# A change to a kernel

A Trainium2 kernel in raw Bass. Each change is traced through the code before it is run; then its result is given, and at the end why.

## The inputs

From the reference program:

~~~python
kernel_name = 'mk_gps_d2_gnn_r16_015d8a'
~~~

The reference program's inputs, by name, type and shape:

~~~text
x: float32 [6250, 256]
src: int32 [100000]
dst: int32 [100000]
edge_weight: float32 [100000]
L0_gnn_W1: float32 [256, 512]
L0_gnn_b1: float32 [512]
L0_gnn_W2: float32 [512, 256]
L0_gnn_b2: float32 [256]
L0_mix_Wq: float32 [256, 256]
L0_mix_Wk: float32 [256, 256]
L0_mix_Wv: float32 [256, 256]
L0_mix_Wm: float32 [256, 256]
L0_mix_W1: float32 [512, 512]
L0_mix_W2: float32 [512, 256]
L0_mix_g1: float32 [256]
L0_mix_b1: float32 [256]
L0_mix_g2: float32 [256]
L0_mix_b2: float32 [256]
L0_ffn_router_w: float32 [32, 256]
L0_ffn_router_b: float32 [32]
L0_ffn_W1: float32 [32, 256, 64]
L0_ffn_b1: float32 [32, 64]
L0_ffn_W2: float32 [32, 64, 256]
L0_ffn_b2: float32 [32, 256]
L1_gnn_weight: float32 [256, 256]
L1_mix_Wq: float32 [4, 256, 256]
L1_mix_Wk: float32 [4, 256, 256]
L1_mix_Wv: float32 [4, 256, 256]
L1_mix_Wo: float32 [4, 256, 256]
L1_mix_bo: float32 [4, 256]
L1_mix_ln1_g: float32 [4, 256]
L1_mix_ln1_b: float32 [4, 256]
L1_mix_W1: float32 [4, 256, 1024]
L1_mix_b1: float32 [4, 1024]
L1_mix_W2: float32 [4, 1024, 256]
L1_mix_b2: float32 [4, 256]
L1_mix_ln2_g: float32 [4, 256]
L1_mix_ln2_b: float32 [4, 256]
L1_ffn_router_w1: float32 [256, 128]
L1_ffn_router_b1: float32 [128]
L1_ffn_router_w2: float32 [128, 6]
L1_ffn_router_b2: float32 [6]
L1_ffn_expert_w1: float32 [6, 256, 256]
L1_ffn_expert_b1: float32 [6, 256]
L1_ffn_expert_w2: float32 [6, 256, 256]
L1_ffn_expert_b2: float32 [6, 256]
L1_ffn_expert_w3: float32 [6, 256, 256]
L1_ffn_expert_b3: float32 [6, 256]
~~~

## The kernel

This version passes the check below. Parts that the changes do not touch are left out, as marked.

~~~python
from contextlib import ExitStack
import concourse.bass as bass
from concourse import mybir
from concourse.alu_op_type import AluOpType as ALU
F32 = mybir.dt.float32
BF16 = mybir.dt.bfloat16
I32 = mybir.dt.int32
U32 = mybir.dt.uint32
ACT = mybir.ActivationFunctionType
AX = mybir.AxisListType
N, D, E = 6250, 256, 100000
T = 125
NT = N // T
CH = 2 * T
NC = N // CH
NP = (NC + 1) // 2
P = 128
EM = E // P
EC = EM + 1
LAST = E - P * EM
STRIP = 14
# ... lines 22 to 24 left out
NG = (E + NT * (GR - 1)) // GR
NS = 2 * NG
# ... lines 27 to 34 left out
ROUND = 12582912.0
GUESS = 0x5F3759DF
MASKED = 1e30
SECOND = 1024.0
PADDING = 1 << 24
HIGH = (SECOND / 2 - 0.5, 1.0 / SECOND)
# ... lines 41 to 81 left out
NX = (2 * N + NEXP1 * (TILE - 1)) // TILE
# ... lines 83 to 85 left out
XRING = 4
# ... lines 87 to 100 left out
class Steps:
    def __init__(self, sem, names, total=NC, base=0):
        self.sem, self.count, self.made = sem, {}, base
# ... lines 104 to 137 left out
class Stages:
    def __init__(self, sem, engine):
        self.sem, self.base, self.names, self.ahead = sem, {}, {}, {}
        self.phase, self.next, self.begun = None, 0, 0
        at = 0
# ... lines 143 to 149 left out
    def done(self, phase, stage, i, s=1):
        names, early = self.names[phase], self.ahead[phase]
        if stage in early:
            if first(i):
                return self.sem, self.base[phase] + 2 * early.index(stage) + s + 1
            i = i - 1
        at = self.base[phase] + 2 * len(early) + 2 * names.index(stage) + s + 1
        return self.sem, i * (2 * len(names)) + at
    def add(self, phase, stage, slots, s=None):
# ... lines 159 to 167 left out
        if stage not in early and len(slots) == 1:
# ... lines 169 to 171 left out
        assert names[self.next // 2] == stage and (self.next % 2 if s else not self.next % 2), stage
        self.next += n
        if stage not in early and len(slots) == 1 and set(names[self.next // 2:]) <= set(early):
# ... lines 175 to 178 left out
    def all(self, phase):
        return self.sem, self.base[phase]
class Transfers:
    def __init__(self, sems, phases):
        self.sems, self.phases = sems, phases
    def done(self, phase, i, s):
        before = self.phases.index(phase) * (NP - s)
        return self.sems[s], 16 * i + 16 * (before + 1)
# ... lines 187 to 219 left out
def first(i):
    return isinstance(i, int) and i == 0
def build(nc, a, out):
    ctx = ExitStack()
    with ctx:
        def sb(name, shape, dt=F32):
            return ctx.enter_context(nc.sbuf_tensor("sb_" + name, shape, dt))
# ... lines 227 to 233 left out
        sorted_d = [dram(f"sorted{e}", [128 * NS, 2]) for e in range(2)]
# ... lines 235 to 237 left out
        free_all = sb("FREE", [128, NT * (D + 1)])
        SUM = [x[0:T, :].rearrange("p (t n) -> p t n", n=D + 1) for x in (state_all, free_all)]
# ... lines 240 to 246 stand in the diff
        rows = sb("rows", [128, RING, D + 1])
        onehot = work["TM"][:, :, :].rearrange("p s n -> p (s n)")[:, 0:RING * T].rearrange("p (u n) -> p u n", n=T)
        srec = sb("srec", [128, NS, 2])
        row_of = sb("row_of", [128, NS])
        gblk = sb("gblk", [1, 2, NG], I32)
        order = sb("order", [1, NT], I32)
        rest = sb("rest", [128, 320])
# ... lines 254 to 258 left out
        iota_b = sb("iota_b", [P, NT])
# ... lines 260 to 283 left out
        col_at, at = {}, 0
# ... lines 285 to 309 left out
        PSUMS = bank[6:8]
# ... lines 311 to 322 left out
        w1_up, w1_down = part(W1, 0, 2, 1024), part(W1, 2048, 8, D)
        w0_up, w0_down = part(free_all, 0, 2, NEXP * HEXP), part(free_all, 4096, 16, D)
        KSB, rowC = W1[0:T, 3584:3840], W1[0:T, 3840:4096]
        KD, CN, CNT = (HT[:, 0, 2 * n:2 * n + 2, 0:128] for n in range(3))
        select = W1[0:NEXP, 0:1024].bitcast(BF16)
        OHT = W1[0:NEXP, 1024:1024 + 2 * CH].rearrange("p (s n) -> p s n", s=2)
        OHM = W1[0:NEXP, 1536:1536 + CH].bitcast(BF16).rearrange("p (s n) -> p s n", s=2)
        bexp0 = W1[0:NEXP, 2048:2048 + D]
        flat = [HT[:, s, :, :].rearrange("p b n -> p (b n)") for s in range(2)]
        ZA = [x.rearrange("p (s t n) -> p s t n", s=2, t=2) for x in
              (VT[:, :, :, :, :].rearrange("p s t k n -> p (s t k n)"), flat[1][0:T, 0:4 * (D + 2)])]
# ... lines 334 to 338 left out
        w1_exp = [W1[:, 0:512 * NEXP1].rearrange("p (e k n) -> p e k n", e=NEXP1, k=2)] + [
            free_all[:, 512 * NEXP1 * m:512 * NEXP1 * (m + 1)].rearrange("p (e k n) -> p e k n", e=NEXP1, k=2)
            for m in range(2)]
        bexp1 = free_all[:, 1024 * NEXP1:1024 * NEXP1 + D * NEXP1].rearrange("p (e n) -> p e n", e=NEXP1)
        w1_rh, w1_router = part(W0, 512, 2, 128), part(W0, 768, 1, NEXP1)
        spare, taken = srec[:, :, :].rearrange("p t c -> p (t c)"), [0]
        def carve(n, of=128):
            taken[0] += n
            assert taken[0] <= 2 * NS
# ... lines 348 to 364 left out
        pad_rows = carve(NEXP1, 1).bitcast(I32)
# ... lines 366 to 368 left out
        exp_of, in_of = (carve(NX, 1).bitcast(I32) for _ in range(2))
# ... lines 370 to 372 left out
        due_of = carve(XRING * NX, 1).bitcast(I32).rearrange("p (q t) -> p q t", q=XRING)
# ... lines 374 to 384 left out
        def xs(n, w=1):
            return free_all[:, n * EC:(n + w) * EC]
        src_i, dst_i, ew = xs(0).bitcast(I32), xs(1).bitcast(I32), xs(2)
        pos = [xs(3).bitcast(U32), free_all[:, 8192:8192 + EC].bitcast(U32)]
        rec = [xs(4, 2), free_all[:, 8192 + EC:8192 + 3 * EC]]
        assert 7 * EC <= 8192
# ... lines 391 to 396 stand in the diff
        def strip(n, w=STRIP + 1):
            at = 8 * EC + 3 * NG + 7 * NT + 128 + NT * (STRIP + 1) * n
# ... lines 399 to 455 left out
        sort_step = sem("sort_step")
# ... lines 457 to 460 left out
        def all_scattered(e):
            return [(scattered[e][h], 16 * ((EC - h + FLYING - 1) // FLYING)) for h in range(FLYING)]
# ... lines 463 to 471 left out
        degree_step = sem("degree_step")
        def wait(engine, mark):
            engine.wait_ge(*mark)
        def hold(engine):
            engine.nop(nofuse=True)
# ... lines 477 to 493 left out
        def enter_c1(engine):
# ... lines 495 to 501 left out
            engine.wait_ge(row_free, RING + 2 * NS)
# ... lines 503 to 511 left out
                         "A1": ["scaled", "normed", "turned", "turned_out", "mixed", "masked", "times_w", "ready",
                                "cleared"]}
# ... lines 514 to 526 stand in the diff
        FIRST_FIELDS = FIRST_COUNTED + 4
        FIRST_GROUPED = FIRST_FIELDS + 9
        FIRST_BASED = FIRST_GROUPED + 2
# ... lines 530 to 541 stand in the diff
            if c == (FIRST_COLUMNS, 0)[e]:
                return PLACED_AT[e]
# ... lines 544 to 546 left out
        def _(sp):
# ... lines 548 to 557 left out
            for dst, source in edges:
                sp.dma_start(dst[0:LAST, EM:EC], source[P * EM:E].rearrange("(p c) -> p c", c=1))\
# ... lines 560 to 572 left out
            def load_a0(i, slots):
                for s in slots:
                    if not first(i):
                        wait(sp, dve_done.done("A0", "z", i - 1, s))
                    sp.dma_start(XC[s], tiles(a["x"])[:, bass.ds(4 * i + 2 * s, 2), :])\
                        .then_inc(x_loaded.sems[s], 16)
            def store_a0(i, slots):
                for s in slots:
                    wait(sp, dve_done.done("A0", "z", i, s))
                    sp.dma_start(tiles(xn0_d)[:, bass.ds(4 * i + 2 * s, 2), :], ZT[s])\
                        .then_inc(z_stored.sems[s], 16)
                for s in slots:
                    wait(sp, act_done.done("A0", "zT", i, s))
                    sp.dma_start(xT_d[bass.ds(2 * i + s, 1), :, :].rearrange("u p (k n) -> p (u k) n", k=2), FT[s])\
                        .then_inc(f_stored.sems[s], 16)
                for s in slots:
                    wait(sp, dve_done.done("A0", "q", i, s))
                    sp.dma_start(tiles(q0_d)[:, bass.ds(4 * i + 2 * s, 2), :], QT[s])\
# ... lines 591 to 597 left out
            def load_b0(i, slots):
                for s in slots:
                    if not first(i):
                        wait(sp, pe_done.done("B0", "qT", i - 1, s))
                    sp.dma_start(QT[s], tiles(q0_d)[:, bass.ds(4 * i + 2 * s, 2), :])\
                        .then_inc(q_loaded.sems[s], 16)
                for s in slots:
                    if not first(i):
                        wait(sp, pe_done.done("B0", "h1", i - 1, s))
                    sp.dma_start(FT[s], xT_d[bass.ds(2 * i + s, 1), :, :].rearrange("u p (k n) -> p (u k) n", k=2))\
# ... lines 608 to 631 left out
            sp.wait_ge(sort_step, PLACED_AT[0] + BLOCKS[0])
# ... lines 633 to 642 left out
            def store_c0(j, into, source, sems):
                for t, b in enumerate(blocks_of(j)):
                    sp.dma_start(tiles(into)[:, bass.ds(b, 1), :], source[j % 2][:, t:t + 1, :]).then_inc(sems[j % 2], 16)
# ... lines 646 to 663 left out
            for n in range(LAYERS):
# ... lines 665 to 680 left out
                def load_b1(i, slots, phase=f"B1.{n}"):
# ... lines 682 to 686 left out
                    if phase == f"B1.{LAYERS - 1}":
                        for s in slots:
                            if not first(i):
                                wait(sp, dve_done.done(phase, "xa", i - 1, s))
                            sp.dma_start(XC[s], tiles(x2_d)[:, bass.ds(4 * i + 2 * s, 2), :]).then_inc(x2_read.sems[s], 16)
# ... lines 692 to 733 left out
            def load_tile(t):
                at = sp.value_load(in_of[0:1, t:t + 1], min_val=0, max_val=NEXP1 * CAP_TILES - 1)
                sp.dma_start(XB[t % XRING].rearrange("p u n -> p (u n)").rearrange("p (t n) -> p t n", t=1),
                             by_tile(zs_d)[:, bass.ds(at, 1), :]).then_inc(tile_loaded[t % XRING], 16)
# ... lines 738 to 748 left out
        def _(pool):
# ... lines 750 to 784 left out
            def scatter(e, c):
                if columns_placed(e, c):
                    pool.wait_ge(sort_step, columns_placed(e, c))
# ... lines 788 to 794 left out
            def gather(e, table, t):
                pool.wait_ge(row_free, e * NS + t + 1)
# ... lines 797 to 801 left out
            def pause(n):
                if n:
                    pool.wait_ge(rested, n)
                nc.gpsimd.memset(rest[:], 0.0).then_inc(rested, 1)
# ... lines 806 to 828 left out
            pool.wait_ge(row_free, RING + NS)
            pool.dma_start(srec[:], sorted_d[1].rearrange("(p t) c -> p t c", p=128)).then_inc(srec_loaded[1], 16)
            wait(pool, c0_pe.end())
            nc.gpsimd.memset(free_all[0:T, :], 0.0).then_inc(sums_zeroed, 1)
# ... lines 833 to 848 left out
            for t in range(NX):
# ... lines 850 to 856 left out
                else:
                    before = [pool.value_load(due_of[0:1, slot, t:t + 1], min_val=32, max_val=32 * (NX // XRING + 1))
                              for slot in range(XRING)]
                    for slot in range(XRING):
                        pool.wait_ge(result_added[slot], before[slot])
# ... lines 862 to 868 left out
        def _(act):
# ... lines 870 to 924 left out
            def body_c0(j):
# ... lines 926 to 933 left out
                def turned(stage, into):
                    if 0 <= c < NC:
                        wait(act, c0_pe.done(stage, c))
                        move(into[c % 2], pfeat(PC[0])).then_inc(*c0_act.add(stage, c))
# ... lines 938 to 1031 left out
            def relu_tile(t, stage, into, source, m):
                wait(act, x_pe.done(stage, t))
# ... lines 1034 to 1036 left out
                ins.then_inc(*x_act.add(stage, t))
# ... lines 1038 to 1053 left out
        def _(dve):
            def self_wait(phase, stage, i, s=1):
                wait(dve, dve_done.done(phase, stage, i, s))
            def rsqrt(v, y, t, half_bits, mark):
                mark(1, nc.vector.tensor_scalar(y.bitcast(I32), v.bitcast(I32), 1, None, ALU.arith_shift_right))
                mark(2, nc.vector.tensor_scalar(v, v, -0.5, None, ALU.mult))
                mark(3, nc.vector.tensor_scalar(y.bitcast(I32), y.bitcast(I32), -1, half_bits, ALU.mult, ALU.add))
# ... lines 1061 to 1064 left out
            def norm(phase, i, slots, source, pre="", ready=None):
# ... lines 1066 to 1075 left out
                for s in slots:
                    self_wait(phase, pre + "stats", i, s)
                    for t in range(2):
                        if t == 0:
                            hold(dve)
# ... lines 1081 to 1089 left out
            def normed(s, dst, x, t):
                return nc.vector.tensor_scalar(dst[:, t, :], x[:, t, :], MV[:, s, t, 0:1], RY[:, s, t:t + 1],
                                               ALU.subtract, ALU.mult)
            def state(i, s):
                return XM[:, bass.ds(4 * i + 2 * s, 2), :]
            for x, pad in ((src_i, PADDING), (dst_i, PADDING), (ew, 0.0)):
                nc.vector.memset(x[:, EM:EC], pad).then_inc(edges_padded, 1)
# ... lines 1097 to 1105 left out
            def steps(count):
                count = [count]
                def step(ins):
                    ins.then_inc(sort_step, 1)
                    count[0] += 1
                    dve.wait_ge(sort_step, count[0])
                return step
# ... lines 1113 to 1115 left out
            def blocks_of_keys(step, key):
                step(nc.vector.tensor_copy(keyf, key))
                step(nc.vector.tensor_scalar(blk, keyf, float((T - 1) / 2), 1.0 / T, ALU.subtract, ALU.mult))
                step(nc.vector.tensor_scalar(blk, blk, ROUND, ROUND, ALU.add, ALU.subtract))
            def halves_of_blocks(step):
                step(nc.vector.tensor_scalar(half, blk, 0.5, 0.5, ALU.subtract, ALU.mult))
                step(nc.vector.tensor_scalar(half, half, ROUND, ROUND, ALU.add, ALU.subtract))
                step(nc.vector.scalar_tensor_tensor(odd, half, -2.0, blk, ALU.mult, ALU.add))
# ... lines 1124 to 1138 stand in the diff
                blocks_of_keys(step, src_i)
                nc.vector.scalar_tensor_tensor(f0, blk, float(-T), keyf, ALU.mult, ALU.add).then_inc(lanes_made, 1)
                dve.wait_ge(lanes_made, 1)
                halves_of_blocks(step)
                for k in range(NT // 2):
                    dve.wait_ge(sort_step, FIRST_READY - NT // 2 + max(k - 1, 0))
                    nc.vector.scalar_tensor_tensor((is_b, scan)[k % 2], half, iota_b[:, k:k + 1], step_of,
                                                   ALU.is_equal, ALU.mult, accum_out=packed[:, k:k + 1])\
                        .then_inc(sort_step, 1)
                dve.wait_ge(sort_step, FIRST_READY)
                step = steps(FIRST_READY)
                decode_counts(step)
                step(nc.vector.tensor_copy(scan, dst_i))
                step(nc.vector.scalar_tensor_tensor(f0, scan, 128.0, f0, ALU.mult, ALU.add))
                step(nc.vector.tensor_copy(f1, ew))
                step(nc.vector.memset(tmp, 0.0))
            def decode_counts(step):
                pairs_of = tot.rearrange("p (k u) -> p k u", u=2)
                first_of, second_of = (pairs_of[:, :, u:u + 1].rearrange("p k u -> p (k u)") for u in range(2))
                both_of = packed[:, 0:NT // 2]
# ... lines 1159 to 1171 stand in the diff
                own = strip_is[:, :, 1:STRIP + 1]
                lanes = iota_b[:].rearrange("p (b u) -> p b u", u=1).to_broadcast([P, NT, STRIP])
                for n in range(STRIPS):
                    columns = slice(STRIP * n, STRIP * (n + 1))
                    if n:
                        step(nc.vector.tensor_copy(strip_is[:, :, 0], strip_sums[:, :, STRIP]))
                    else:
                        step(nc.vector.tensor_scalar(strip_is[:, :, 0], base, -1.0, None, ALU.add))
                    step(nc.vector.tensor_tensor(own, blk[:, columns].rearrange("p (u c) -> p u c", u=1)
                                                 .to_broadcast([P, NT, STRIP]), lanes, ALU.is_equal))
                    step(nc.vector.tensor_tensor_scan(strip_sums.rearrange("p b c -> p (b c)"),
                                                      strip_keep.rearrange("p b c -> p (b c)"),
# ... lines 1184 to 1190 stand in the diff
                masks.append(strip_is.rearrange("p b c -> p (b c)")[:, 0:EC - FIRST_COLUMNS])
                counts = [x[:, columns] for x in (scan, lane)]
                done = {}
                def after(*marks):
                    dve.wait_ge(sort_step, max([FIRST_REST] + [done[x] for x in marks if x in done]))
                def mark(ins, *of):
                    ins.then_inc(sort_step, 1)
                    done[of] = FIRST_REST + len(done) + 1
                for b in range(NT + 2):
                    if b < NT:
                        after(("copy", b - 4))
                        mark(nc.vector.tensor_scalar(masks[b % 4], blk[:, columns], iota_b[:, b:b + 1], None, ALU.is_equal),
                             "is", b)
                    if 0 <= b - 1 < NT:
                        after(("is", b - 1), ("copy", b - 3))
                        mark(nc.vector.tensor_tensor_scan(counts[(b - 1) % 2], masks[(b - 1) % 4], tmp[:, columns],
                                                          strip_sums[:, b - 1, STRIP:STRIP + 1], ALU.add, ALU.add),
                             "scan", b - 1)
                    if 0 <= b - 2:
                        after(("scan", b - 2), ("copy", b - 3))
# ... lines 1211 to 1238 stand in the diff
                step(nc.vector.memset(start, 0.0))
                step(nc.vector.tensor_scalar(gr, TOT, *to_groups, ALU.mult, ALU.add))
                step(nc.vector.tensor_scalar(gr, gr, ROUND, ROUND, ALU.add, ALU.subtract))
                step(nc.vector.tensor_scalar(grT[:], TOTT, *to_groups, ALU.mult, ALU.add))
                step(nc.vector.tensor_scalar(grT[:], grT[:], ROUND, ROUND, ALU.add, ALU.subtract))
                step(nc.vector.scalar_tensor_tensor(key_row, gr, 64.0, iota_b[:], ALU.mult, ALU.add))
                step(nc.vector.scalar_tensor_tensor(keyT[:], grT[:], 64.0, iota_p[0:NT, :], ALU.mult, ALU.add))
                step(nc.vector.tensor_scalar(is_lower[0:NT, :], key_row[0:NT, :], keyT[:], None, ALU.is_gt))
                step(nc.vector.tensor_copy(gr_wide, grT[:].to_broadcast([NT, 128])))
# ... lines 1248 to 1273 stand in the diff
                step(nc.vector.tensor_tensor(endT[:], baseT[:], grT[:], ALU.add))
                step(nc.vector.tensor_tensor(endT[:], endT[:], lastT[:], ALU.add))
                step(nc.vector.tensor_scalar(begun, iota_g, baseT[:], None, ALU.is_ge))
                step(nc.vector.scalar_tensor_tensor(within, iota_g, endT[:], begun, ALU.is_ge, ALU.subtract))
                if e == 0:
                    step(nc.vector.tensor_scalar(placed_at[0:NT, :], iota_b[0:NT, :], rankT[:], None, ALU.is_equal))
                dve.wait_ge(sort_sums, 3 * e + 3)
# ... lines 1281 to 1292 stand in the diff
            sort_first_strips()
            sort_first_rest()
# ... lines 1295 to 1298 left out
            def begin_a0(i, slots):
                norm("A0", i, slots, lambda s: XC[s], ready=lambda s: wait(dve, x_loaded.done("A0", i, s)))
                for s in slots:
                    if not first(i):
                        wait(dve, pe_done.done("A0", "zT", i - 1, s))
                        wait(dve, z_stored.done("A0", i - 1, s))
                    normed(s, ZT[s], XC[s], 0)
                    normed(s, ZT[s], XC[s], 1).then_inc(*dve_done.add("A0", "z", slots, s))
# ... lines 1307 to 1313 stand in the diff
                        .then_inc(*dve_done.add("A0", "kmin", slots, s))
                for s in slots:
                    wait(dve, pe_done.done("A0", "q", i, s))
                    if not first(i):
# ... lines 1318 to 1325 left out
                for s in slots:
                    wait(dve, pe_done.done("A0", "ctx", i, s))
                    if s == 1:
                        self_wait("A0", "ctx", i, 0)
                    elif not first(i):
# ... lines 1331 to 1337 stand in the diff
                if phase == "A0":
                    for k in range(2):
                        ins = nc.vector.tensor_scalar(KD[:, k, :], ident[:], CTX[:, k, 128:129], None, ALU.mult)
                    ins.then_inc(context_step, 1)
                    for k in range(2):
                        ins = nc.vector.scalar_tensor_tensor(CN[:, k, :], CTX[:, k, 0:128], float(N), blocks[:],
# ... lines 1344 to 1354 left out
                wait(dve, context(phase, "ready"))
                nc.vector.memset(RUN[:], LOWEST)
# ... lines 1357 to 1364 stand in the diff
            dve.wait_ge(degree_step, 1)
            def begin_b0(i, slots):
                for s in slots:
                    wait(dve, q_loaded.done("B0", i, s))
                    if not first(i):
# ... lines 1370 to 1387 left out
            def body_b0(i, slots, after):
                norm("B0", i, slots, lambda s: ptok(PB[s]), ready=lambda s: wait(dve, pe_done.done("B0", "msg", i, s)))
# ... lines 1390 to 1398 stand in the diff
                    if not first(i):
                        wait(dve, k_stored.done("B0", i - 1, s))
                    nc.vector.tensor_tensor(KT[s], ZT[s], XC[s], ALU.add)\
                        .then_inc(*dve_done.add("B0", "ox", slots, s))
                for s in slots:
# ... lines 1404 to 1410 stand in the diff
                    normed(s, TM[s], ptok(PA[s]), 0)
                    normed(s, TM[s], ptok(PA[s]), 1).then_inc(*dve_done.add("B0", "oz", slots, s))
# ... lines 1413 to 1416 left out
                for s in slots:
                    self_wait("B0", "og", i, s)
# ... lines 1419 to 1427 stand in the diff
            def one_hots(turn):
                dve.wait_ge(row_free, turn * RING + (NS + RING))
                lanes = srec[:, bass.ds(turn * RING, RING), 0:1].to_broadcast([128, RING, T])
                nc.vector.tensor_tensor(onehot, iota_t[:].rearrange("p (u n) -> p u n", u=1).to_broadcast([128, RING, T]),
                                        lanes, ALU.is_equal).then_inc(onehot_made, RING)
            def add_groups(e, turn, g0, g1):
                for g in range(g0, g1):
                    b = dve.value_load(gblk[0:1, e, bass.ds(turn * GROUPS + g, 1)], min_val=0, max_val=NT - 1)
                    dve.wait_ge(row_free, turn * RING + (e * NS + RING + 2 * g + 2))
                    dve.wait_ge(group_added, turn * GROUPS + (e * NG + 2 + g))
                    sums = SUM[e][:, bass.ds(b, 1), :]
# ... lines 1439 to 1450 left out
            def add_sums(phase, i, slots):
                for s in slots:
                    wait(dve, z_loaded.done(phase, i, s))
                    if not first(i):
                        wait(dve, pe_done.done(phase, "hT", i - 1, s))
                    nc.vector.tensor_tensor(KT[s], ZT[s], SUM[1][:, bass.ds(4 * i + 2 * s, 2), 0:D], ALU.add)\
                        .then_inc(*dve_done.add(phase, "h", slots, s))
            def take_records(e):
                dve.wait_ge(srec_loaded[e], 16)
                count = [4 * e]
                def step(ins):
                    ins.then_inc(srec_taken, 1)
                    count[0] += 1
                    dve.wait_ge(srec_taken, count[0])
                word = srec[:, :, 0:1].rearrange("p t u -> p (t u)")
                step(nc.vector.tensor_scalar(row_of[:], word, 62.0, 1.0 / 128, ALU.subtract, ALU.mult))
                step(nc.vector.tensor_scalar(row_of[:], row_of[:], ROUND, ROUND, ALU.add, ALU.subtract))
                step(nc.vector.scalar_tensor_tensor(word, row_of[:], -128.0, word, ALU.mult, ALU.add))
                step(nc.vector.tensor_copy(row_of[:].bitcast(U32), row_of[:]))
            def make_one_hots(g):
                for u in range(2 * g, 2 * g + 2):
                    if u < NS:
                        dve.wait_ge(row_free, u + 1)
                        nc.vector.tensor_scalar(onehot[:, u % RING, :], iota_t[:], srec[:, u, 0:1], srec[:, u, 1:2],
                                                ALU.is_equal, ALU.mult).then_inc(onehot_made, 1)
            def add_group(g):
# ... lines 1477 to 1479 left out
                sums = SUM[0][:, bass.ds(b, 1), :]
                nc.vector.tensor_tensor(sums, sums, PSUMS[g % 2][0:T, 0:D + 1].rearrange("p (u n) -> p u n", u=1),
                                        ALU.add).then_inc(group_added, 1)
            def of_block(b):
                return XM[:, bass.ds(b, 1), :].rearrange("p u n -> p (u n)")
            def norm_c0(pre, j, sources):
# ... lines 1486 to 1490 left out
                hold(dve)
# ... lines 1492 to 1610 left out
            for n in range(LAYERS):
                def body_a1(j, n=n):
                    def after(stage, i=j):
                        wait(dve, a1_dve[n].done(stage, i))
# ... lines 1615 to 1697 left out
                def begin_b1(i, slots, phase=f"B1.{n}"):
# ... lines 1699 to 1706 left out
                    norm(phase, i, slots, lambda s: state(i, s),
                         ready=lambda s: (self_wait(phase, "bo", i, s), hold(dve)))
# ... lines 1709 to 1785 left out
            def body_c1(j):
                def made(stage, ins, n=j):
                    ins.then_inc(*c1_dve.add(stage, n))
                    wait(dve, c1_dve.done(stage, n))
# ... lines 1790 to 1849 left out
                if j >= 0:
# ... lines 1851 to 1854 left out
                    wait(dve, c1_pe.done("rank", j))
                    made("at", nc.vector.tensor_tensor(
                        AT[:, 0:n], PSUMS[1][0:T, 0:8 * n].rearrange("p (t e) -> p t e", t=n),
                        CAPS.rearrange("p (u e) -> p u e", u=1).to_broadcast([T, n, 8]), ALU.add))
# ... lines 1859 to 1861 left out
                    made("pos", nc.vector.tensor_reduce(POSF[:, at:at + n], PROD[:, 0:n], AX.X, ALU.add))
                    made("index", nc.vector.tensor_copy(POS[:, at:at + n], POSF[:, at:at + n]))
                    made("add", nc.vector.tensor_reduce(ADD, PAIR[:, 0:n].rearrange("p t e -> p e t"), AX.X, ALU.add))
# ... lines 1865 to 1868 left out
            def step(name, ins):
                ins.then_inc(route_step, 1)
                counts[0] += 1
                assert ROUTE_STEPS[counts[0] - 1] == name
                dve.wait_ge(route_step, counts[0])
# ... lines 1874 to 1906 left out
            def take_weights(t, m):
                if t >= 2:
                    wait(dve, x_pe.done("ab"[m], t - 2))
                nc.vector.tensor_copy(WX[m][t % 2].rearrange("p k (u n) -> p u k n", u=1),
                                      w1_exp[m][:, bass.ds(of_tile[t], 1), :, :]).then_inc(*x_dve.add(f"w{m}", t))
            def results_due():
# ... lines 1913 to 1923 left out
                due_step(XRING + 4, nc.vector.tensor_scalar(due, due, ROUND, ROUND, ALU.add, ALU.subtract))
                due_step(XRING + 5, nc.vector.tensor_scalar(due, due, 1.0, 32.0, ALU.max, ALU.mult))
                due_step(XRING + 6, nc.vector.tensor_copy(due_of, due))
            for b in range(-2, NX + 1):
# ... lines 1928 to 1930 left out
                if t < NX:
# ... lines 1932 to 1935 left out
                    nc.vector.tensor_copy(BIAS[:, t % XRING], biases[:, :, bass.ds(e, 1), :])\
# ... lines 1937 to 1941 left out
                    nc.vector.scalar_tensor_tensor(SHARES[:, t % SRING], XB[q][:, :, OWNER:OWNER + 2], exp_all[:, t:t + 1],
                                                   XB[q][:, :, SHARE:SHARE + 2], ALU.is_equal, ALU.mult)\
# ... lines 1944 to 1947 left out
                    nc.vector.tensor_copy(OUT_AT[:, t % SRING], XB[q][:, :, ROW]).then_inc(*x_dve.add("at", t))
# ... lines 1949 to 1951 left out
                if t >= 0:
# ... lines 1953 to 1955 left out
                    nc.vector.tensor_tensor(YB[t % XRING], PSUMS[t % 2][:, :].rearrange("p (u n) -> p u n", u=2),
                                            bexp1[:, bass.ds(of_tile[t], 1), :].to_broadcast([128, 2, D]), ALU.add)\
                        .then_inc(*x_dve.add("y", t))
        @block.tensor
        def _(pe):
# ... lines 1961 to 1982 left out
            def sort_counts(e):
                pe.wait_ge(sort_step, COUNTED_AT[e])
# ... lines 1985 to 1988 left out
                pe.wait_ge(sort_step, GROUPED_AT[e])
                nc.tensor.matmul(PSUMS[1][:, 0:NT], gr_wide, is_lower[0:NT, :], start=True, stop=True)
                nc.tensor.matmul(PSUMS[1][0:NT, 64:65], is_lower[0:NT, :], grT[:], start=True, stop=True)
# ... lines 1992 to 1998 stand in the diff
                                           start=True, stop=True)
                ins.then_inc(sort_sums, 1)
            def sum_groups(e, turn, g0, g1):
                for u in range(2 * g0, 2 * g1):
                    pe.wait_ge(gathered[u], turn * 16 + (16 * (e * NS // RING + 1)))
                    pe.wait_ge(onehot_made, turn * RING + (e * NS + u + 1))
# ... lines 2005 to 2035 left out
            def body_a0(i, slots):
                for s in slots:
                    wait(pe, dve_done.done("A0", "z", i, s))
                    if not first(i):
                        wait(pe, dve_done.done("A0", "q", i - 1, s))
                    turn_tok(pfeat(PA[s]), ZT[s]).then_inc(*pe_done.add("A0", "zT", slots, s))
                for s in slots:
                    wait(pe, act_done.done("A0", "zT", i, s))
                    if not first(i):
                        wait(pe, dve_done.done("A0", "ctx", i - 1, s))
                    tokens(ptok(PB[s]), FT[s], wk).then_inc(*pe_done.add("A0", "k", slots, s))
                for s in slots:
                    if not first(i):
# ... lines 2049 to 2056 left out
            def add_context(dst, s):
                for k in range(2):
                    for t in range(2):
                        ins = nc.tensor.matmul(dst[:, 256 * k:256 * k + 129], KT[s][:, t, 128 * k:128 * k + 128],
                                               VT[:, s, t, k, :], start=(t == 0), stop=(t == 1))
# ... lines 2062 to 2250 left out
            for n in range(LAYERS):
# ... lines 2252 to 2301 left out
                def body_b1(i, slots, after, phase=f"B1.{n}", begin_next=begin_b1):
# ... lines 2303 to 2315 left out
                    def down(p, stage):
                        for s in slots:
# ... lines 2318 to 2320 left out
                            tokens(ptok(PA[s]), HT[:, s], w1_down, 2 * p, 2 * p + 2, p == 0, p == 3)\
                                .then_inc(*pe_done.add(phase, stage, slots, s))
# ... lines 2323 to 2344 left out
            def body_c1(j):
# ... lines 2346 to 2362 left out
                if j >= 0:
                    n = 2 * len_of(j)
                    wait(pe, c1_dve.done("pair", j))
                    rank = PSUMS[1][0:T, 0:8 * n].rearrange("p (t e) -> p t e", t=n)
# ... lines 2367 to 2370 left out
                    nc.tensor.matmul(rank, ones[0:T, 0:T], ACC.rearrange("p (u e) -> p u e", u=1).to_broadcast([T, n, 8]),
                                     start=False, stop=True, skip_group_check=True).then_inc(*c1_pe.add("rank", j))
# ... lines 2373 to 2472 left out
~~~

## The check

Each version is built for the chip and then run in the instruction-level simulator with its race detector on. The run must end, and the outputs must be finite and agree with the reference within bounds. A version can fail by a data race, a semaphore race, a deadlock, NaN or inf, wrong values, a read of memory that it has not written, or a refusal by the build. The simulator fills memory that was never written with NaN and refuses most reads of bytes that still belong to an earlier tile.

## Change 1, to the kernel above

~~~diff
--- before.py
+++ after.py
@@ -240,7 +240,8 @@
         XM = SUM[0][:, :, 0:D]
         MVA = sb("MVA", [T, NT, 2])
         work = {n: sb("work_" + n, [128, 2, 512]) for n in ("XC", "ZT", "QT", "KT", "TM", "FT", "QF")}
-        VT = sb("VT", [T, 2, 2, 2, 129])
+        VT_all = sb("VT", [128, 2, 2, 2, 129])
+        VT = VT_all[0:T, :, :, :, :]
         HT = sb("HT", [128, 2, 8, CH])
         W0 = sb("W0", [128, 2048])
         W1 = sb("W1", [128, 4096])
@@ -391,6 +392,8 @@
         keyf, blk, is_b, scan, rank, start, lane, tmp = (state_all[:, n * EC:(n + 1) * EC] for n in range(8))
         half, odd, step_of = keyf, lane, start
         iota_g, begun, within = (state_all[0:NT, n:n + NG] for n in range(8 * EC, 8 * EC + 3 * NG, NG))
+        blk_kept, at_kept, is_kept, counts_kept = blk, rank, [is_b, lane], [scan, tmp]
+        base_kept = sb("base_kept", [128, NT])
         tot, gr, key_row, base, packed, is_lower, placed_at = (
             state_all[:, n:n + NT] for n in range(8 * EC + 3 * NG, 8 * EC + 3 * NG + 7 * NT, NT))
         gr_wide = state_all[0:NT, 8 * EC + 3 * NG + 7 * NT:8 * EC + 3 * NG + 7 * NT + 128]
@@ -514,13 +517,6 @@
         def context(phase, step):
             before = sum(len(CONTEXT_STEPS[kind(p)]) for p in CONTEXTS[:CONTEXTS.index(phase)])
             return context_step, before + CONTEXT_STEPS[kind(phase)].index(step) + 1
-        PREPARED = 13
-        RANKED = PREPARED + 2 * NT
-        COUNTED = RANKED + 3
-        DECODED = COUNTED + 6
-        GROUPED = DECODED + 9
-        BASED = GROUPED + 2
-        PLACE = 2 * NT + 6
         BLOCKS = (10, 8)
         FIRST_READY = 7 + NT // 2
         FIRST_COUNTED = FIRST_READY + 3
@@ -530,12 +526,21 @@
         STRIP_STEPS = 5 + 5
         FIRST_REST = FIRST_BASED + STRIP_STEPS * STRIPS
         FIRST_PLACED = FIRST_REST + 3 * NT + 5
-        SORT_BASE = (0, FIRST_PLACED + BLOCKS[0])
-        COUNTED_AT = (FIRST_COUNTED, SORT_BASE[1] + COUNTED)
-        DECODED_AT = (FIRST_FIELDS, SORT_BASE[1] + DECODED)
-        GROUPED_AT = (FIRST_GROUPED, SORT_BASE[1] + GROUPED)
-        PLACED_AT = (FIRST_PLACED, SORT_BASE[1] + BASED + PLACE)
-        SORT_END = PLACED_AT[1] + BLOCKS[1]
+        SECOND_BEGUN = FIRST_PLACED + BLOCKS[0]
+        SECOND_READY = SECOND_BEGUN + 11
+        SECOND_COUNTED = SECOND_READY + NT // 2 + 3
+        SECOND_GROUPED = SECOND_COUNTED + 9
+        SECOND_BASED = SECOND_GROUPED + 3
+        BESIDE = 2 * NP
+        SECOND_KEPT = SECOND_BASED + 1
+        SECOND_HALF = SECOND_KEPT + 3 * BESIDE
+        SECOND_REST = SECOND_HALF + BLOCKS[1]
+        SECOND_PLACED = SECOND_REST + 3 * (NT - BESIDE) + 6
+        COUNTED_AT = (FIRST_COUNTED, SECOND_COUNTED)
+        DECODED_AT = (FIRST_FIELDS, SECOND_COUNTED)
+        GROUPED_AT = (FIRST_GROUPED, SECOND_GROUPED)
+        BLOCKS_AT = (FIRST_PLACED, SECOND_HALF)
+        PLACED_AT = (FIRST_PLACED, SECOND_PLACED)
         def columns_placed(e, c):
             if e == 0 and c < FIRST_COLUMNS and c % STRIP == 0:
                 return FIRST_BASED + STRIP_STEPS * (c // STRIP + 1)
@@ -1124,15 +1129,49 @@
                 step(nc.vector.tensor_scalar(step_of, odd, SECOND - 1.0, 1.0, ALU.mult, ALU.add))
             def sort_prepare_second():
                 f0, f1 = fields_of(1)
-                step = steps(SORT_BASE[1])
+                step = steps(SECOND_BEGUN)
                 blocks_of_keys(step, dst_i)
                 step(nc.vector.scalar_tensor_tensor(f0, blk, float(-T), keyf, ALU.mult, ALU.add))
                 halves_of_blocks(step)
                 step(nc.vector.tensor_copy(scan, src_i))
                 step(nc.vector.scalar_tensor_tensor(f0, scan, 128.0, f0, ALU.mult, ALU.add))
                 step(nc.vector.memset(f1, 1.0))
-                step(nc.vector.memset(rank, 0.0))
-                step(nc.vector.memset(tmp, 0.0))
+            def sort_second_count(k):
+                dve.wait_ge(sort_step, k + SECOND_READY)
+                nc.vector.scalar_tensor_tensor(is_b, half, iota_b[:, bass.ds(k, 1)], step_of, ALU.is_equal, ALU.mult,
+                                               accum_out=packed[:, bass.ds(k, 1)]).then_inc(sort_step, 1)
+            def sort_second_counted():
+                dve.wait_ge(sort_step, SECOND_COUNTED - 3)
+                decode_counts(steps(SECOND_COUNTED - 3))
+            def sort_second_keep():
+                dve.wait_ge(sort_step, SECOND_KEPT - 1)
+                nc.vector.memset(at_kept, 0.0).then_inc(sort_step, 1)
+            def sort_second_place(c, n):
+                j, stage = n % 2, n // 2
+                b = 2 * c + j
+                rest = isinstance(c, int) and b >= BESIDE
+                begun = (SECOND_REST - 3 * BESIDE if rest else SECOND_KEPT) + n
+                fresh = n == 0 and (first(c) or (rest and b == BESIDE))
+                dve.wait_ge(sort_step, c * 6 + (begun if n == 5 or fresh else begun - 1))
+                if stage == 2:
+                    hold(dve)
+                if stage == 0:
+                    ins = nc.vector.tensor_scalar(is_kept[j], blk_kept, iota_b[:, bass.ds(b, 1)], None, ALU.is_equal)
+                elif stage == 1:
+                    ins = nc.vector.tensor_tensor_scan(counts_kept[j], is_kept[j], is_kept[j], base_kept[:, bass.ds(b, 1)],
+                                                       ALU.add, ALU.max)
+                else:
+                    ins = nc.vector.copy_predicated(at_kept, is_kept[j].bitcast(I32), counts_kept[j])
+                ins.then_inc(sort_step, 1)
+            def sort_second_slots():
+                dve.wait_ge(sort_step, SECOND_PLACED - 6)
+                step, at, slot = steps(SECOND_PLACED - 6), at_kept, is_kept[0]
+                step(nc.vector.tensor_scalar(at, at, -1.0, None, ALU.add))
+                step(nc.vector.tensor_scalar(slot, at, 63.5, 1.0 / 128, ALU.subtract, ALU.mult))
+                step(nc.vector.tensor_scalar(slot, slot, ROUND, ROUND, ALU.add, ALU.subtract))
+                step(nc.vector.scalar_tensor_tensor(at, slot, -128.0, at, ALU.mult, ALU.add))
+                step(nc.vector.scalar_tensor_tensor(at, at, float(NS), slot, ALU.mult, ALU.add))
+                step(nc.vector.tensor_copy(pos[1], at))
             def sort_first_counts():
                 f0, f1 = fields_of(0)
                 step = steps(0)
@@ -1159,13 +1198,13 @@
                 step(nc.vector.tensor_scalar(second_of, both_of, *HIGH, ALU.subtract, ALU.mult))
                 step(nc.vector.tensor_scalar(second_of, second_of, ROUND, ROUND, ALU.add, ALU.subtract))
                 step(nc.vector.scalar_tensor_tensor(first_of, second_of, -SECOND, both_of, ALU.mult, ALU.add))
-            def slots_placed(step, e, columns):
+            def slots_placed(step, columns):
                 at, slot = (x[:, columns] for x in (start, lane))
                 step(nc.vector.tensor_scalar(slot, at, 63.5, 1.0 / 128, ALU.subtract, ALU.mult))
                 step(nc.vector.tensor_scalar(slot, slot, ROUND, ROUND, ALU.add, ALU.subtract))
                 step(nc.vector.scalar_tensor_tensor(at, slot, -128.0, at, ALU.mult, ALU.add))
                 step(nc.vector.scalar_tensor_tensor(at, at, float(NS), slot, ALU.mult, ALU.add))
-                step(nc.vector.tensor_copy(pos[e][:, columns], at))
+                step(nc.vector.tensor_copy(pos[0][:, columns], at))
             def sort_first_strips():
                 dve.wait_ge(strip_kept, 2)
                 step = steps(FIRST_BASED)
@@ -1184,7 +1223,7 @@
                                                       strip_is.rearrange("p b c -> p (b c)"), 0.0, ALU.mult, ALU.add))
                     step(nc.vector.tensor_tensor(strip_own, own, strip_sums[:, :, 1:STRIP + 1], ALU.mult))
                     step(nc.vector.tensor_reduce(start[:, columns], strip_own.rearrange("p b c -> p c b"), AX.X, ALU.add))
-                    slots_placed(step, 0, columns)
+                    slots_placed(step, columns)
             def sort_first_rest():
                 columns = slice(FIRST_COLUMNS, EC)
                 masks = [x[:, columns] for x in (is_b, rank, keyf)]
@@ -1211,28 +1250,7 @@
                         mark(nc.vector.copy_predicated(start[:, columns], masks[(b - 2) % 4].bitcast(I32),
                                                        counts[(b - 2) % 2]), "copy", b - 2)
                 dve.wait_ge(sort_step, FIRST_PLACED - 5)
-                slots_placed(steps(FIRST_PLACED - 5), 0, columns)
-            def sort_rank(e, k):
-                before = SORT_BASE[e] + PREPARED
-                dve.wait_ge(sort_step, k * 4 + before)
-                nc.vector.scalar_tensor_tensor(is_b, half, iota_b[:, bass.ds(k, 1)], step_of, ALU.is_equal, ALU.mult)\
-                    .then_inc(sort_step, 1)
-                dve.wait_ge(sort_step, k * 4 + (before + 1))
-                nc.vector.tensor_tensor_scan(scan, is_b, tmp, 0.0, ALU.add, ALU.add).then_inc(sort_step, 1)
-                dve.wait_ge(sort_step, k * 4 + (before + 2))
-                nc.vector.tensor_copy(packed[:, bass.ds(k, 1)], scan[:, EC - 1:EC]).then_inc(sort_step, 1)
-                hold(dve)
-                nc.vector.copy_predicated(rank, is_b.bitcast(I32), scan).then_inc(sort_step, 1)
-            def sort_decode(e):
-                dve.wait_ge(sort_step, SORT_BASE[e] + RANKED)
-                step = steps(SORT_BASE[e] + RANKED)
-                decode_counts(step)
-                step(nc.vector.tensor_scalar(is_b, rank, *HIGH, ALU.subtract, ALU.mult))
-                step(nc.vector.tensor_scalar(is_b, is_b, ROUND, ROUND, ALU.add, ALU.subtract))
-                step(nc.vector.scalar_tensor_tensor(rank, is_b, -SECOND, rank, ALU.mult, ALU.add))
-                step(nc.vector.tensor_tensor(is_b, is_b, rank, ALU.subtract))
-                step(nc.vector.tensor_tensor(is_b, is_b, odd, ALU.mult))
-                step(nc.vector.tensor_tensor(rank, rank, is_b, ALU.add))
+                slots_placed(steps(FIRST_PLACED - 5), columns)
             def sort_groups(e):
                 dve.wait_ge(sort_sums, 3 * e + 1)
                 step = steps(DECODED_AT[e])
@@ -1248,26 +1266,10 @@
                 dve.wait_ge(sort_sums, 3 * e + 2)
                 step(nc.vector.tensor_copy(base, BASE))
                 step(nc.vector.scalar_tensor_tensor(base, base, float(GR), BEFORE, ALU.mult, ALU.add))
-            is_b2 = lane
-            def sort_start(k):
-                before = SORT_BASE[1] + BASED
-                for j, buffer in enumerate((is_b, is_b2)):
-                    dve.wait_ge(sort_step, k * 4 + (before + j - 1))
-                    nc.vector.tensor_scalar(buffer, blk, iota_b[:, bass.ds(2 * k + j, 1)],
-                                            base[:, bass.ds(2 * k + j, 1)], ALU.is_equal, ALU.mult)\
-                        .then_inc(sort_step, 1)
-                for j, buffer in enumerate((is_b, is_b2)):
-                    dve.wait_ge(sort_step, k * 4 + (before + 2 * j + 1))
-                    nc.vector.tensor_tensor(start, start, buffer, ALU.add)\
-                        .then_inc(sort_step, 1)
-            def sort_place_second():
-                begun = SORT_BASE[1] + BASED + 2 * NT
-                dve.wait_ge(sort_step, begun)
-                step = steps(begun)
-                step(nc.vector.scalar_tensor_tensor(start, start, -1.0, rank, ALU.add, ALU.add))
-                slots_placed(step, 1, slice(0, EC))
+                if e == 1:
+                    step(nc.vector.tensor_copy(base_kept[:], base))
             def sort_blocks(e):
-                step = steps(PLACED_AT[e])
+                step = steps(BLOCKS_AT[e])
                 step(nc.vector.tensor_copy(baseT[:], BASET))
                 step(nc.vector.tensor_copy(rankT[:], RANKT))
                 step(nc.vector.tensor_scalar(lastT[:], rankT[:], float(NT - 1), float(NG), ALU.is_equal, ALU.mult))
@@ -1281,12 +1283,9 @@
                 step(nc.vector.tensor_scalar(gblk[:, e, :], TILE_OF, -1.0, None, ALU.mult))
                 if e == 0:
                     step(nc.vector.tensor_copy(order[:], ORDER))
-            def rank_beside(i, h):
+            def count_beside(i, h):
                 if not (isinstance(i, int) and 4 * i + 2 * h >= NT):
-                    sort_rank(1, i * 2 + h)
-            def start_beside(i, h):
-                if not (isinstance(i, int) and 4 * i + 2 * h >= NT):
-                    sort_start(i * 2 + h)
+                    sort_second_count(i * 2 + h)
             dve.wait_ge(consts_made, 8)
             sort_first_counts()
             sort_groups(0)
@@ -1307,7 +1306,7 @@
             def body_a0(i, slots, after):
                 if after:
                     begin_a0(i + 1, after)
-                rank_beside(i, 0)
+                count_beside(i, 0)
                 for s in slots:
                     wait(dve, pe_done.done("A0", "k", i, s))
                     nc.vector.tensor_scalar(KT[s], ptok(PB[s]), 0.0, None, ALU.min)\
@@ -1331,7 +1330,7 @@
                         self_wait("A0", "ctx", i - 1, 1)
                     nc.vector.tensor_tensor(CTX[:], CTX[:], PB[s][:, :].rearrange("p (k n) -> p k n", k=2)[:, :, 0:129],
                                             ALU.add).then_inc(*dve_done.add("A0", "ctx", slots, s))
-                rank_beside(i, 1)
+                count_beside(i, 1)
             pairs_next(dve, begin_a0, body_a0)
             self_wait("A0", "ctx", NP - 1)
             def make_context(phase):
@@ -1357,8 +1356,9 @@
                 nc.vector.memset(CTX[:], 0.0).then_inc(context_step, 1)
                 wait(dve, context(phase, "cleared"))
             make_context("A0")
-            sort_decode(1)
+            sort_second_counted()
             sort_groups(1)
+            sort_second_keep()
             enter(dve, "B0")
             dve.wait_ge(weights_loaded["B0"], weight_loads["B0"])
             nc.vector.tensor_tensor(rowB[:], rowB[:], rowC, ALU.add).then_inc(degree_step, 1)
@@ -1390,9 +1390,10 @@
                 for s in slots:
                     normed(s, TM[s], ptok(PB[s]), 0)
                     normed(s, TM[s], ptok(PB[s]), 1).then_inc(*dve_done.add("B0", "m", slots, s))
+                for n in range(3):
+                    sort_second_place(i, n)
                 if after:
                     begin_b0(i + 1, after)
-                start_beside(i, 0)
                 for s in slots:
                     wait(dve, z_loaded.done("B0", i, s))
                     wait(dve, x_loaded.done("B0", i, s))
@@ -1404,7 +1405,8 @@
                     self_wait("B0", "ox", i, s)
                     nc.vector.tensor_tensor(KT[s], KT[s], both(rowB[:]), ALU.add)\
                         .then_inc(*dve_done.add("B0", "or", slots, s))
-                start_beside(i, 1)
+                for n in range(3, 6):
+                    sort_second_place(i, n)
                 norm("B0", i, slots, lambda s: ptok(PA[s]), "o",
                      ready=lambda s: wait(dve, pe_done.done("B0", "out", i, s)))
                 for s in slots:
@@ -1419,9 +1421,12 @@
                     nc.vector.tensor_tensor(KT[s], KT[s], TM[s], ALU.add)\
                         .then_inc(*dve_done.add("B0", "r", slots, s))
             pairs_next(dve, begin_b0, body_b0)
-            sort_place_second()
             sort_blocks(1)
-            dve.wait_ge(sort_step, SORT_END)
+            for c in range(NP, NT // 2):
+                for n in range(6):
+                    sort_second_place(c, n)
+            sort_second_slots()
+            dve.wait_ge(sort_step, SECOND_PLACED)
             nc.vector.memset(zero[:], 0.0)
             nc.vector.memset(state_all[0:T, :], 0.0).then_inc(agg_zeroed, 1)
             dve.wait_ge(agg_zeroed, 1)
@@ -1992,7 +1997,7 @@
                 nc.tensor.matmul(PSUMS[1][0:NT, 65:66], is_lower[0:NT, :], ones[0:NT, 0:1], start=True, stop=True)\
                     .then_inc(sort_sums, 1)
             def sort_tiles(e):
-                pe.wait_ge(sort_step, PLACED_AT[e] + 8 - e)
+                pe.wait_ge(sort_step, BLOCKS_AT[e] + 8 - e)
                 ins = nc.tensor.matmul(PSUMS[1][0:1, 0:NG], iota_p[0:NT, :], within, start=True, stop=True)
                 if e == 0:
                     ins = nc.tensor.matmul(PSUMS[1][0:1, NG:NG + NT], iota_p[0:NT, :], placed_at[0:NT, :],
~~~

### Trace

1. Hunks in order.
 - VT becomes a 125-row view of a 128-row tensor.
 - New names alias blk, rank, is_b, lane, scan and tmp, and `base_kept` [128, 50] is added.
 - The step constants are renumbered.
 - `sort_prepare_second` loses two memsets. New functions count, keep, place and make slots.
 - `slots_placed` loses its `e`.
 - `sort_rank`, `sort_decode`, `sort_start` and `sort_place_second` go.
 - `sort_groups(1)` gains a copy, and `sort_blocks` is based on `BLOCKS_AT`.
 - A0 calls `count_beside`, once before and once after its work.
 - After A0 come `sort_second_counted`, the groups and the keep.
 - B0 calls the place steps 0..2 and 3..5.
 - After B0: blocks, remaining places, slots.
 - PE `sort_tiles` waits on `BLOCKS_AT`.

2. VT. Bytes per partition stay 2·2·2·129·4, since a tensor reserves them on all partitions. `VT[:, s, t, k, :]` and the five-index slice with rearrange apply to an access pattern as well as to a tensor. Does any row beyond 124 get read? The printed uses go through the view, so no. `base_kept` adds 200 bytes. The space total cannot be formed, because several allocations are left out.

3. Constants. N=6250 gives NT=50, NC=25, NP=13, EC=782, BESIDE=26. Prepare: `blocks_of_keys` 3, f0 1, `halves_of_blocks` 4 (its last line makes `step_of`), scan copy 1, f0 1, f1 memset 1. That is 11, which is SECOND_READY − SECOND_BEGUN.

4. Counting in A0. `count_beside(i,h)` uses k=2i+h. i=0 gives k=0,1; i=6 gives 12,13; i=12 gives 24, and h=1 is skipped since 4·12+2=50. That is 25 counts. Count k waits `k + SECOND_READY`, so each waits for every earlier step, and reuse of the single `is_b` is ordered. Trip k=0 needs 11 after BEGUN, which prepare supplies.
 Is the accumulator output the right total? It has the same form as `sort_first_counts`: weights 1 or 1024, with at most 782 per partition, so the two halves do not mix. The new feature is a register-held column in `accum_out`. The old code wrote that same column with a dynamic `tensor_copy`, and the scalar `iota_b` column was already dynamic. The Trainium skill's page on VectorE calls such an op two instructions, with the accumulator read as its own output. It states no bar on a register address there, though that does not itself establish builder support; a small residual risk remains.

5. Decode. `sort_second_counted` waits SECOND_COUNTED−3 = READY+25 and then makes three steps (`second_of` twice, `first_of`), reaching SECOND_COUNTED, PE's `COUNTED_AT[1]`. The removed rank decode served only the packed ranks. `sort_groups(1)` has nine steps (start, gr twice, grT twice, key_row, keyT, is_lower, gr_wide), giving GROUPED = COUNTED+9. Then come base, base and the `base_kept` copy: 3, giving SECOND_BASED. The memset of start destroys `step_of`, but the counts are complete by then.

6. Keep. It waits SECOND_KEPT−1 = SECOND_BASED and zeroes rank, bringing the count to KEPT. This replaces the removed memset before any reader. The tmp memset is gone too. Is tmp read unwritten? It is now `counts_kept[1]`, written by stage 1 at n=3 before the copy at n=5, so it is not.

7. Place, c=0 (K = SECOND_KEPT):
 - n=0 waits K and makes `is_kept[0]`.
 - n=1 waits K and makes `is_kept[1]`.
 - n=2 waits K+1, so mask 0 is complete, and scans into scan.
 - n=3 waits K+2, so mask 1 is complete, and scans into tmp.
 - n=4 waits K+3, so scan 0 is complete, and copies into rank.
 - n=5 waits K+5, so copy 0 and scan 1 are complete.

 The skill's VectorE page warns that queue order does not make a same-engine read-after-write safe; each pair here has a semaphore wait.

8. Place, c=1. n=0 waits K+5: copy 0 of c=0 has finished, so is_b may be overwritten while copy 1 reads lane and tmp. n=1 waits K+6: copy 1 has finished before lane changes. n=3's tmp and n=4's second write of rank come after that. The middle trip c=6 is the same at K+36. c=12 handles b=24,25 and ends at K+78 = SECOND_HALF, six steps per trip for all 13 trips, including the one with a single slot.
 `lane` is also `odd`; its last reader is `step_of` in prepare, before A0. `blk` is written in prepare and by nothing printed afterwards.

9. Values. The scan gives max(mask + state, mask) with the state starting at base ≥ 0, so it is base plus the inclusive count. The old result was start − 1 + rank, the same number. Padding keys match no block: rank stays 0 and becomes −1, as before. Both scan inputs are the same tensor at partition 0, so the quadrant hazard does not arise. A tensor scalar as `initial` was already used in the first sort.

10. `sort_blocks(1)` starts at SECOND_HALF: baseT, rankT, lastT, endT twice, begun, within = 7, then after `sort_sums` 6 gblk = 8 = BLOCKS[1]. PE `sort_tiles(1)` waits SECOND_HALF+8−1, exactly after within. Does the pending copy of b=25 clash? Blocks touch state_all from 8·EC up and separate tensors; rank lies in slot 4, so they are disjoint. All `sort_step` increments come from the DVE.

11. Rest: c=13..24, b=26..49. With `rest`, the wait is 6c + SECOND_REST − 78 + n when n is 5 or the step is fresh, and one less otherwise. At c=13, n=0 is fresh and waits SECOND_REST; at c=24, n=5 waits REST+71 and makes REST+72. The constant 3·24+6 then gives SECOND_PLACED after six slot steps, and `sort_second_slots` starts at REST+72. Its last step writes all 782 columns of `pos[1]`, and the scatter waits `PLACED_AT[1]`, that count.

12. Could SORT_END's removal free a buffer early? The DVE waits SECOND_PLACED before zeroing `state_all`, and PE's read of within is closed by the `sort_sums` wait in blocks; `pos[1]` lies in free_all. Other uses of the deleted names, if any, would be in lines left out. New local names (`rest`, `at`, `n`, `c`) do not disturb a printed closure.

13. Forecast. No counting error, unordered pair or changed value was found. The riskiest access is mask reuse in the two-deep placement, closed by `dve.wait_ge(sort_step, c * 6 + (begun if n == 5 or fresh else begun - 1))`. The dynamic `accum_out` and the unsummed space leave a little doubt; a pass is expected.

Verdict before the run: it passes the check (chance of passing: 86 in 100).

### Result

The version passed the check. It also gave the right result on a Trainium2 chip.

## Why change 1 passed

A near version failed with a data race:

~~~text
RaceCondition: Single-core race (core 0)
READ(sb_W1) without proper synchronization with prior op WRITE(sb_W1) which is DVE instruction #824, but this READ is only synchronized with DVE instructions through #822.
Prior Instruction I-27719 : DVE Memset out=[dt.float32@sb_W1_set+3086:[[4096, 128], [1, 782]]] mode=Const constant=0  update:S[sort_step]++1
Current Instruction I-27732 : DVE TensorTensor wait:S[weights_B0]>=96 out=[dt.float32@sb_rowB_set:[[256, 125], [1, 256]]] in=[dt.float32@sb_rowB_set:[[256, 125], [1, 256]], dt.float32@sb_W1_set+3840:[[4096, 125], [1, 256]]] op=AluOpType.add  update:S[degree_step]++1
~~~

From that version to this one:

~~~diff
--- before.py
+++ after.py
@@ -393,8 +393,5 @@
         half, odd, step_of = keyf, lane, start
         iota_g, begun, within = (state_all[0:NT, n:n + NG] for n in range(8 * EC, 8 * EC + 3 * NG, NG))
-        blk_kept, at_kept = W1[:, 2304:2304 + EC], W1[:, 2304 + EC:2304 + 2 * EC]
-        kept = free_all[:, 8192 + 3 * EC:8192 + 5 * EC].rearrange("p (n c) -> p n c", n=2)
-        is_kept = [kept[:, n, :] for n in range(2)]
-        counts_kept = [VT_all[:, :, :, :, :].rearrange("p s t k n -> p (s t k n)")[:, 0:EC], free_all[:, 8192:8192 + EC]]
+        blk_kept, at_kept, is_kept, counts_kept = blk, rank, [is_b, lane], [scan, tmp]
         base_kept = sb("base_kept", [128, NT])
         tot, gr, key_row, base, packed, is_lower, placed_at = (
@@ -536,5 +533,5 @@
         SECOND_BASED = SECOND_GROUPED + 3
         BESIDE = 2 * NP
-        SECOND_KEPT = SECOND_BASED + 2
+        SECOND_KEPT = SECOND_BASED + 1
         SECOND_HALF = SECOND_KEPT + 3 * BESIDE
         SECOND_REST = SECOND_HALF + BLOCKS[1]
@@ -1148,6 +1145,5 @@
                 decode_counts(steps(SECOND_COUNTED - 3))
             def sort_second_keep():
-                dve.wait_ge(sort_step, SECOND_KEPT - 2)
-                nc.vector.tensor_copy(blk_kept, blk).then_inc(sort_step, 1)
+                dve.wait_ge(sort_step, SECOND_KEPT - 1)
                 nc.vector.memset(at_kept, 0.0).then_inc(sort_step, 1)
             def sort_second_place(c, n):
~~~

The delicate point is where the second sort's kept buffers live while B0 runs. This version sets `blk_kept, at_kept, is_kept, counts_kept = blk, rank, [is_b, lane], [scan, tmp]`, all in `state_all`. The printed B0 lines use none of those bytes for anything else, and `dve.wait_ge(sort_step, SECOND_PLACED)` stands before `state_all` is zeroed.

The near version set `at_kept` to `W1[:, 2304 + EC:2304 + 2 * EC]`. With EC = 782 that is columns 3086 to 3867. `rowC` is `W1[0:T, 3840:4096]`, so 28 columns, 3840 to 3867, are shared. The message names this pair: memset I-27719 at `sb_W1_set+3086`, then I-27732 reading `sb_W1_set+3840`. The read is synchronized with DVE only through #822, and the memset is #824. Its wait is on `weights_B0`, which does not cover the memset.

The memset in `sort_second_keep` still has no wait straight after it. Now it writes `rank`, so the `rowB` addition shares no bytes with it. Its first consumer chain begins at SECOND_KEPT, and the first copy into `at_kept` comes after that. The deciding rule, from the VectorE skill page and the message, is that queue order on one engine does not order a read after a write. Ordering the near version's pair would still leave zeros over those 28 columns of `rowC` if its load came first (not run).

The trace in hindsight. The forecast was right. Recounted, 25 counts, the waits K to K+5, K+78 = SECOND_HALF, 8 block steps and REST+72 all agree. Step 9's "the same number" is off by one as written: the placed value is base plus the inclusive count, and it equals the old start − 1 + rank only after the first step of `sort_second_slots` subtracts 1. Steps 7, 8 and 11 decided the internal ordering. The trace named mask reuse as the riskiest access. It closed the end of the buffers' life in step 12 but did not ask what B0's own operands overlap, which is where the near version broke; the alias line closes that. Step 8's "before A0" and step 10's "All `sort_step` increments come from the DVE" rest partly on left-out lines. The result settles the doubts about the register-held `accum_out` column and about space.

To carry over. When scratch is kept alive into a later phase through slices of a shared buffer, compute each slice's column range against every named view of that buffer which the phase reads. For any overlap, look for a completion wait even when both accesses are on VectorE, and check that the write does not destroy live data.
